# A change to a kernel

A Trainium2 kernel in raw Bass. Each change is traced through the code before it is run; then its result is given, and at the end why.

## The inputs

From the reference program:

~~~python
kernel_name = 'mk_macaron_d1_jaxref_r8_1ba0fc'
_drawn_inputs = setup_inputs
def setup_inputs(seed: int=0):
    np.random.seed(seed)
    _w = jnp.asarray
    def _L0_attn_setup():
        import jax, jax.numpy as jnp
        import numpy as np
        DIM = 128
        HEADS = 16
        DIM_HEAD = 64
        INNER = HEADS * DIM_HEAD
        EPS = 1e-10
        def safe_softmax(s):
            m = jnp.max(s, axis=-1, keepdims=True)
            e = jnp.exp(s - m)
            return e / (jnp.sum(e, axis=-1, keepdims=True) + EPS)
        key = jax.random.key(seed)
        ks = jax.random.split(key, 6)
        B, N = (4, 256)
        x = jax.random.normal(ks[0], (B, N, DIM), dtype=jnp.float32)
        s_in = 1.0 / np.sqrt(DIM)
        s_inner = 1.0 / np.sqrt(INNER)
        Wq = jax.random.uniform(ks[1], (INNER, DIM), jnp.float32, -s_in, s_in)
        Wk = jax.random.uniform(ks[2], (INNER, DIM), jnp.float32, -s_in, s_in)
        Wv = jax.random.uniform(ks[3], (INNER, DIM), jnp.float32, -s_in, s_in)
        Wo = jax.random.uniform(ks[4], (DIM, INNER), jnp.float32, -s_inner, s_inner)
        bo = jax.random.uniform(ks[5], (DIM,), jnp.float32, -s_inner, s_inner)
        return {'x': x, 'Wq': Wq, 'Wk': Wk, 'Wv': Wv, 'Wo': Wo, 'bo': bo}
    _L0_attn_in = _L0_attn_setup()
    def _L0_ffn_setup():
        import jax, jax.numpy as jnp
        import numpy as np
        TOP_K = 8
        key = jax.random.key(seed)
        k0, k1, k2, k3, k4 = jax.random.split(key, 5)
        B, S, D, E, F = (4, 256, 128, 64, 96)
        scale = 0.02
        return {'hidden_states': jax.random.normal(k0, (B, S, D), dtype=jnp.float32), 'gate_w': jax.random.normal(k1, (E, D), dtype=jnp.float32) * scale, 'gate_proj': jax.random.normal(k2, (E, D, F), dtype=jnp.float32) * scale, 'up_proj': jax.random.normal(k3, (E, D, F), dtype=jnp.float32) * scale, 'down_proj': jax.random.normal(k4, (E, F, D), dtype=jnp.float32) * scale}
    _L0_ffn_in = _L0_ffn_setup()
    _d = {'L0_attn_x': _L0_attn_in['x'], 'L0_attn_Wq': _L0_attn_in['Wq'], 'L0_attn_Wk': _L0_attn_in['Wk'], 'L0_attn_Wv': _L0_attn_in['Wv'], 'L0_attn_Wo': _L0_attn_in['Wo'], 'L0_attn_bo': _L0_attn_in['bo'], 'L0_ffn_gate_w': _L0_ffn_in['gate_w'], 'L0_ffn_gate_proj': _L0_ffn_in['gate_proj'], 'L0_ffn_up_proj': _L0_ffn_in['up_proj'], 'L0_ffn_down_proj': _L0_ffn_in['down_proj']}
    _x0 = _d['L0_attn_x']
    _d['L0_attn_x'] = jax.random.normal(jax.random.fold_in(jax.random.key(seed), 1), (16, 256, 128), dtype=_x0.dtype)
    del _x0
    return _d
def setup_inputs(seed=0):
    import zlib
    import numpy as np
    out = dict(_drawn_inputs(seed))
    spreads = {}
    factors = {'L0_attn_Wq': 4.633,
     'L0_attn_Wk': 4.598,
     'L0_attn_bo': 2.804,
     'L0_ffn_gate_w': 8.0,
     'L0_ffn_gate_proj': 8.0,
     'L0_ffn_up_proj': 8.0,
     'L0_ffn_down_proj': 8.0}
    for name, (base, spread) in spreads.items():
        noise = np.random.default_rng([zlib.crc32(name.encode()), seed]).standard_normal(out[name].shape)
        drawn = base * np.exp(spread * noise) if base else spread * noise
        out[name] = jnp.asarray(drawn.astype(out[name].dtype))
    for name, factor in factors.items():
        out[name] = (out[name] * factor).astype(out[name].dtype)
    return out
~~~

## The kernel

This version passes the check below.

~~~python
import concourse.bass as bass
from concourse import mybir
from contextlib import ExitStack
FP32 = mybir.dt.float32
FP32R = mybir.dt.float32r
ALU = mybir.AluOpType
ACT = mybir.ActivationFunctionType
AX = mybir.AxisListType
P = 128
D = 128
BATCH, SEQ = 16, 256
E, F, TOP_K = 64, 96, 8
HEADS, DH = 16, 64
INNER = HEADS * DH
LN_EPS, SOFTMAX_EPS = 1e-5, 1e-10
TILES = BATCH * SEQ // P
BT = 4
NB = BT * P
BLOCKS = TILES // BT
GE = 4
GROUPS = E // GE
FS = P // GE
CPG = F // FS
CHUNKS = GROUPS * CPG
GW = CPG * P
UNROLL = 2
GPL = 2
LAG = 3
PAIR_CHUNKS = UNROLL * CHUNKS
STATS_AT, NORM_AT, TURN_AT, SPLIT_AT, LOGIT_AT, SHIFT_AT = 3, 6, 9, 11, 14, 17
EXP_AT, PROB_AT, TOP_AT, PICK_AT, WEIGHT_AT, WTURN_AT, WCOPY_AT = 19, 22, 25, 28, 31, 34, 36
PAIRS = HEADS // 2
PROB_SLOTS = 4
def macaron_block(nc, x, wq, wk, wv, wo, bo, gate_w, gate_proj, up_proj, down_proj, out):
    x_v = x.rearrange("b (p s) d -> p b (s d)", s=2)
    out_v = out.rearrange("b (p s) d -> p b (s d)", s=2)
    ctx = ExitStack()
    with ctx:
        def sb(name, shape, dt=FP32, scope=ctx):
            return scope.enter_context(nc.sbuf_tensor(name, shape, dt))
        def sem(name):
            return ctx.enter_context(nc.semaphore(name))
        def weight_parts(name, scope=ctx):
            hi = sb(f"{name}_hi", [P, GROUPS, GW], FP32R, scope)
            with nc.sbuf_tensor(f"{name}_raw", [P, GROUPS, GW], FP32) as raw:
                pass
            return raw, hi, sb(f"{name}_lo", [P, GROUPS, GW], FP32R, scope)
        gate_raw, gate_hi, gate_lo = weight_parts("gate")
        up_raw, up_hi, up_lo = weight_parts("up")
        xs = sb("xs", [P, TILES + BT, D])
        ident = sb("ident", [P, P])
        rw = sb("rw", [P, E])
        rw_hi = sb("rw_hi", [P, E], FP32R)
        rw_lo = sb("rw_lo", [P, E], FP32R)
        stats = sb("stats", [P, BT, 6])
        mean_var = sb("mean_var", [P, BT, 2])
        var_eps = sb("var_eps", [P, BT])
        rstd = sb("rstd", [P, BT])
        neg_half = sb("neg_half", [P, BT])
        spare = sb("spare", [P, 1])
        with ExitStack() as ffn_scope:
            def fb(name, shape, dt=FP32):
                return sb(name, shape, dt, ffn_scope)
            down_raw, down_hi, down_lo = weight_parts("down", ffn_scope)
            spread = fb("spread", [P, GROUPS, P], FP32R)
            act_buf = fb("act_buf", [P, 3, NB])
            h_hi = fb("h_hi", [P, LAG, NB], FP32R)
            h_lo = fb("h_lo", [P, LAG, NB], FP32R)
            xnT_hi = fb("xnT_hi", [P, 2, NB], FP32R)
            xnT_lo = fb("xnT_lo", [P, 2, NB], FP32R)
            wT = fb("wT", [P, 2, NB], FP32R)
            rows = fb("rows", [P, BT, D])
            yT = rows[:, :, :].rearrange("p t d -> p (t d)")
            probs = fb("probs", [P, BT, E])
            rest = fb("rest", [P, BT, E])
            best = fb("best", [P, BT, TOP_K])
            col = fb("col", [P, 6, BT])
        with ExitStack() as attn_scope:
            def ab(name, shape, dt=FP32):
                return sb(name, shape, dt, attn_scope)
            w_hi = ab("w_hi", [P, 3, INNER], FP32R)
            w_lo = ab("w_lo", [P, 3, INNER], FP32R)
            wo_s = ab("wo_s", [P, PAIRS, D])
            bias_row = ab("bias_row", [1, D])
            ones_row = ab("ones_row", [1, P])
            qk_hi = ab("qk_hi", [P, PAIRS, 2, SEQ], FP32R)
            qk_lo = ab("qk_lo", [P, PAIRS, 2, SEQ], FP32R)
            v_s = ab("v_s", [P, 2, INNER])
            prob = ab("prob", [P, PROB_SLOTS, 2, SEQ])
            probT = ab("probT", [P, 4, 2, SEQ])
            ctxT = ab("ctxT", [P, 2, SEQ])
            a_rows = ab("a_rows", [P, 2, D])
            a_xnT_hi = ab("a_xnT_hi", [P, SEQ], FP32R)
            a_xnT_lo = ab("a_xnT_lo", [P, SEQ], FP32R)
            neg_max = ab("neg_max", [P, HEADS, 2])
            row_sum = ab("row_sum", [P, HEADS, 2])
            row_inv = ab("row_inv", [P, HEADS, 2])
        bank = [ctx.enter_context(nc.psum_tensor(f"bank{i}", [P, 512], FP32)) for i in range(8)]
        consts = sem("consts")
        first_x_in = sem("first_x_in")
        x_in = sem("x_in")
        x_out = sem("x_out")
        small_in = sem("small_in")
        rw_split = sem("rw_split")
        def feed_forward(block, ph, loads):
            def s(name):
                return sem(f"{name}{ph}")
            NW = len(loads)
            WAYS = [[s(f"weight_in{g}_{m}_") for m in range(NW)] for g in range(GROUPS // GPL)]
            weight_hi, weight_lo = s("weight_hi"), s("weight_lo")
            chain = s("chain")
            var_ready, rstd_ready, xn_ready = s("var_ready"), s("rstd_ready"), s("xn_ready")
            xn_turned, xnT_ready = s("xn_turned"), s("xnT_ready")
            logits_done, shifted, exp_done = s("logits_done"), s("shifted"), s("exp_done")
            weights_ready, weights_turned, wT_ready = s("weights_ready"), s("weights_turned"), s("wT_ready")
            spread_made, spread_done, gate_done, up_done = s("spread_made"), s("spread_done"), s("gate_done"), s("up_done")
            silu_done, scaled, h_done = s("silu_done"), s("scaled"), s("h_done")
            hi_done, lo_done, down_done = s("hi_done"), s("lo_done"), s("down_done")
            yT_done, y_turned, x_added = s("yT_done"), s("y_turned"), s("x_added")
            gate_ps, up_ps, w_ps = bank[0:2], bank[2:5], bank[5]
            y_ps, aux = bank[6], bank[7]
            SPLITS = [(g, m) for g in range(GROUPS) for m in range(NW)]
            EARLY = 2 * NW
            def splits_at(c):
                return [n for n in range(EARLY, len(SPLITS)) if (n - EARLY) * CPG // NW == c]
            def split_count(g, m):
                return SPLITS.index((g, m)) + 1
            def over_pairs(engine, body):
                body(0, True)
                with engine.Fori(1, BLOCKS // UNROLL) as i:
                    body(i, False)
            def positions():
                for c in range(PAIR_CHUNKS):
                    yield c, c // CHUNKS, c % CHUNKS
            def block_before(first, blk, k):
                return k == LAG and not (first and blk == 0)
            @block.sync
            def _(sp):
                if ph == 0:
                    sp.dma_start(xs[:, 0:BT, :].rearrange("p (b s) d -> p b (s d)", s=2), x_v[:, 0:2, :]).then_inc(first_x_in, 16)
                for g in range(GROUPS // GPL):
                    for m, (view, raw, _hi, _lo) in enumerate(loads):
                        some = slice(g * GPL, (g + 1) * GPL)
                        sp.dma_start(raw[:, some, :], view[:, some, :]).then_inc(WAYS[g][m], 16)
                    if ph == 0 and g == 0:
                        sp.dma_start(xs[:, BT:TILES, :].rearrange("p (b s) d -> p b (s d)", s=2), x_v[:, 2:BATCH, :]).then_inc(x_in, 16)
                if ph == 1:
                    with sp.Fori(0, BLOCKS) as i:
                        sp.wait_ge(x_added, i + 1)
                        sp.dma_start(out_v[:, bass.ds(2 * i, 2), :],
                                     xs[:, bass.ds(BT * i, BT), :].rearrange("p (b s) d -> p b (s d)", s=2)).then_inc(x_out, 16)
                    sp.wait_ge(x_out, 16 * BLOCKS)
            @block.gpsimd
            def _(pool):
                if ph == 0:
                    nc.gpsimd.memset(neg_half[:, :], -0.5).then_inc(consts, 1)
                    nc.gpsimd.memset(ident[:, :], 0.0).then_inc(consts, 1)
                    nc.gpsimd.memset(xs[:, TILES:TILES + BT, :], 0.0).then_inc(consts, 1)
                    pool.wait_ge(consts, 3)
                    nc.gpsimd.affine_select(out=ident[:, :], in_=ident[:, :], compare_op=ALU.not_equal, fill=1.0,
                                            base=0, pattern=[[-1, P]], channel_multiplier=1).then_inc(consts, 1)
                def rstd_of(count):
                    pool.wait_ge(var_ready, count)
                    nc.gpsimd.tensor_tensor(rstd[:, :], var_eps[:, :], neg_half[:, :], ALU.pow).then_inc(rstd_ready, 1)
                rstd_of(1)
                nc.gpsimd.memset(spread[:, :, :].bitcast(FP32), 0.0).then_inc(spread_made, 1)
                wide = spread[:, :, :].rearrange("p g (i k) -> p (g i) k", k=FS)
                for n in range(2):
                    pool.wait_ge(spread_made, n + 1)
                    nc.gpsimd.affine_select(out=wide, in_=wide.bitcast(FP32), compare_op=ALU.not_equal, fill=1.0,
                                            base=-E * n, pattern=[[-1, E], [0, FS]], channel_multiplier=1).then_inc(spread_made, 1)
                def body(i, first):
                    for c, blk, k in positions():
                        if k == STATS_AT:
                            rstd_of(i * UNROLL + blk + 2)
                        pool.wait_ge(hi_done, i * PAIR_CHUNKS + c + 1)
                        if not first or c >= LAG:
                            pool.wait_ge(down_done, i * PAIR_CHUNKS + c - LAG + 1)
                        nc.gpsimd.tensor_tensor(h_lo[:, c % LAG, :], act_buf[:, c % 3, :], h_hi[:, c % LAG, :].bitcast(FP32),
                                                ALU.subtract).then_inc(lo_done, 1)
                over_pairs(pool, body)
            @block.scalar
            def _(act):
                if ph == 0:
                    act.dma_start(rw[:, :], gate_w).then_inc(small_in, 16)
                def high_part(n):
                    g, m = SPLITS[n]
                    _view, raw, hi, _lo = loads[m]
                    act.wait_ge(WAYS[g // GPL][m], 16)
                    nc.scalar.activation(hi[:, g, :], raw[:, g, :], ACT.Copy).then_inc(weight_hi, 1)
                def exp_of(count):
                    act.wait_ge(shifted, count)
                    nc.scalar.activation(probs[:, :, :], rest[:, :, :], ACT.Exp).then_inc(exp_done, 1)
                def take_yT(down):
                    act.wait_ge(down_done, down)
                    nc.scalar.activation(yT[:, :], y_ps[:, :], ACT.Copy).then_inc(yT_done, 1)
                for n in range(EARLY):
                    high_part(n)
                exp_of(1)
                def high_h(i, c, reused):
                    act.wait_ge(h_done, i * PAIR_CHUNKS + c + 1)
                    if reused:
                        act.wait_ge(down_done, i * PAIR_CHUNKS + c + 1 - LAG)
                    nc.scalar.activation(h_hi[:, c % LAG, :], act_buf[:, c % 3, :], ACT.Copy).then_inc(hi_done, 1)
                def body(i, first):
                    for c, blk, k in positions():
                        act.wait_ge(gate_done, i * PAIR_CHUNKS + c + 1)
                        if not first or c >= 3:
                            act.wait_ge(lo_done, i * PAIR_CHUNKS + c - 2)
                        nc.scalar.activation(act_buf[:, c % 3, :], gate_ps[c % 2][:, :], ACT.Silu).then_inc(silu_done, 1)
                        if not first or c >= 1:
                            high_h(i, c - 1, not first or c - 1 >= LAG)
                        if first:
                            for n in splits_at(c):
                                high_part(n)
                        if block_before(first, blk, k):
                            take_yT(i * PAIR_CHUNKS + blk * CHUNKS)
                        if k == EXP_AT:
                            exp_of(i * UNROLL + blk + 2)
                over_pairs(act, body)
                high_h(0, BLOCKS * CHUNKS - 1, True)
                take_yT(BLOCKS * CHUNKS)
            @block.tensor
            def _(pe):
                def split_product(ps, hi, lo, m_hi, m_lo, start, stop):
                    nc.tensor.matmul(ps, hi, m_hi, start=start, stop=False)
                    nc.tensor.matmul(ps, hi, m_lo, start=False, stop=False)
                    return nc.tensor.matmul(ps, lo, m_hi, start=False, stop=stop)
                def turn_rows(ready, count, done):
                    pe.wait_ge(ready, count)
                    for t in range(BT):
                        last = nc.tensor.transpose(aux[:, t * P:(t + 1) * P], rows[:, t, :], ident[:, :])
                    last.then_inc(done, 1)
                def logits(count, slot):
                    pe.wait_ge(xnT_ready, count)
                    for t in range(BT):
                        a, b = t * P, (t + 1) * P
                        last = split_product(aux[:, t * E:(t + 1) * E], xnT_hi[:, slot, a:b], xnT_lo[:, slot, a:b],
                                             rw_hi[:, :], rw_lo[:, :], True, True)
                    last.then_inc(logits_done, 1)
                def turn_y(count, routings):
                    pe.wait_ge(yT_done, count)
                    pe.wait_ge(wT_ready, routings)
                    for t in range(BT):
                        last = nc.tensor.transpose(aux[:, t * P:(t + 1) * P], yT[:, t * P:(t + 1) * P], ident[:, :])
                    last.then_inc(y_turned, 1)
                pe.wait_ge(consts, 4)
                if ph == 0:
                    pe.wait_ge(rw_split, 2)
                turn_rows(xn_ready, 1, xn_turned)
                logits(1, 0)
                def split_weights(first, blk, g, m):
                    if first and blk == 0 and (g, m) in SPLITS:
                        pe.wait_ge(weight_lo, split_count(g, m))
                def gate_up(i, c, first):
                    blk, k = c // CHUNKS, c % CHUNKS
                    G, a, b = k // CPG, (k % CPG) * P, (k % CPG + 1) * P
                    if k == 0:
                        pe.wait_ge(xnT_ready, i * UNROLL + blk + 1)
                    if not first or c >= 2:
                        pe.wait_ge(silu_done, i * PAIR_CHUNKS + c - 1)
                    if k % CPG == 0 and NW == 3:
                        split_weights(first, blk, G, 1)
                    split_product(gate_ps[c % 2][:, :], gate_hi[:, G, a:b], gate_lo[:, G, a:b],
                                  xnT_hi[:, blk, :], xnT_lo[:, blk, :], True, True).then_inc(gate_done, 1)
                    if not first or c >= 3:
                        pe.wait_ge(h_done, i * PAIR_CHUNKS + c - 2)
                    split_product(up_ps[c % 3][:, :], up_hi[:, G, a:b], up_lo[:, G, a:b],
                                  xnT_hi[:, blk, :], xnT_lo[:, blk, :], True, True).then_inc(up_done, 1)
                def spread_weights(i, c, first):
                    blk, G = c // CHUNKS, c % CHUNKS // CPG
                    if G == 0:
                        pe.wait_ge(wT_ready, i * UNROLL + blk + 1)
                    if not first or c >= 1:
                        pe.wait_ge(scaled, i * PAIR_CHUNKS + c)
                    nc.tensor.matmul(w_ps[:, :], spread[:, G, :], wT[:, blk, :],
                                     start=True, stop=True).then_inc(spread_done, 1)
                def down(i, d, first, taken):
                    kd = d % CHUNKS
                    G, a, b = kd // CPG, (kd % CPG) * P, (kd % CPG + 1) * P
                    pe.wait_ge(lo_done, i * PAIR_CHUNKS + d + 1)
                    if kd % CPG == 0:
                        split_weights(first, d // CHUNKS, G, NW - 1)
                    if taken is not None:
                        pe.wait_ge(yT_done, taken)
                    split_product(y_ps[:, :], down_hi[:, G, a:b], down_lo[:, G, a:b],
                                  h_hi[:, d % LAG, :], h_lo[:, d % LAG, :], kd == 0, kd == CHUNKS - 1).then_inc(down_done, 1)
                def body(i, first):
                    for c, blk, k in positions():
                        if first and c == 0:
                            for ahead in range(LAG):
                                gate_up(i, ahead, first)
                            turn_rows(weights_ready, 2, weights_turned)
                            pe.wait_ge(spread_made, 3)
                        if not first or c >= LAG:
                            gate_up(i, c, first)
                        if k % CPG == 0:
                            spread_weights(i, c, first)
                        before = i * UNROLL + blk
                        if not first or c >= LAG:
                            down(i, c - LAG, first, before if block_before(first, blk, k) else None)
                        if block_before(first, blk, k):
                            turn_y(before, before + 1)
                        nxt = before + 2
                        if k == TURN_AT:
                            turn_rows(xn_ready, nxt, xn_turned)
                        if k == LOGIT_AT:
                            logits(nxt, 1 - blk)
                        if k == WTURN_AT:
                            turn_rows(weights_ready, 2 * nxt, weights_turned)
                over_pairs(pe, body)
                for d in range(BLOCKS * CHUNKS - LAG, BLOCKS * CHUNKS):
                    down(0, d, False, None)
                turn_y(BLOCKS, BLOCKS + 1)
            @block.vector
            def _(dve):
                if ph == 0:
                    dve.wait_ge(small_in, 16)
                    nc.vector.tensor_copy(rw_hi[:, :], rw[:, :]).then_inc(rw_split, 1)
                    dve.wait_ge(rw_split, 1)
                    nc.vector.tensor_tensor(rw_lo[:, :], rw[:, :], rw_hi[:, :].bitcast(FP32), ALU.subtract).then_inc(rw_split, 1)
                    dve.wait_ge(first_x_in, 16)
                    dve.wait_ge(consts, 4)
                CHAIN = 2 + 5 + 7
                def over_experts(a):
                    return a.unsqueeze(2).broadcast_to([P, BT, E])
                def stage(k, tile0, done, nth, slot):
                    def step(ins, n):
                        ins.then_inc(chain, 1)
                        dve.wait_ge(chain, done + n)
                    if k == STATS_AT:
                        for t in range(BT):
                            last = nc.vector.bn_stats(stats[:, t, :], xs[:, bass.ds(tile0 + t, 1), :].rearrange("p a d -> p (a d)"))
                        step(last, 1)
                        nc.vector.memset(spare[:, :], 0.0)
                        for t in range(BT):
                            last = nc.vector.bn_aggr(mean_var[:, t, :], stats[:, t, :])
                        step(last, 2)
                        nc.vector.tensor_scalar(var_eps[:, :], mean_var[:, :, 1], LN_EPS, None, ALU.add).then_inc(var_ready, 1)
                    if k == NORM_AT:
                        dve.wait_ge(rstd_ready, nth)
                        for t in range(BT):
                            last = nc.vector.tensor_scalar(rows[:, t, :], xs[:, bass.ds(tile0 + t, 1), :].rearrange("p a d -> p (a d)"),
                                                           mean_var[:, t, 0:1], rstd[:, t:t + 1], ALU.subtract, ALU.mult)
                        last.then_inc(xn_ready, 1)
                    if k == SPLIT_AT:
                        dve.wait_ge(xn_turned, nth)
                        step(nc.vector.tensor_copy(xnT_hi[:, slot, :], aux[:, :]), 3)
                        nc.vector.tensor_tensor(xnT_lo[:, slot, :], aux[:, :], xnT_hi[:, slot, :].bitcast(FP32),
                                                ALU.subtract).then_inc(xnT_ready, 1)
                    lg = aux[:, 0:BT * E].rearrange("p (t e) -> p t e", e=E)
                    if k == SHIFT_AT:
                        dve.wait_ge(logits_done, nth)
                        step(nc.vector.tensor_reduce(col[:, 0, :], lg, AX.X, ALU.max), 4)
                        nc.vector.tensor_tensor(rest[:, :, :], lg, over_experts(col[:, 0, :]), ALU.subtract).then_inc(shifted, 1)
                    if k == PROB_AT:
                        dve.wait_ge(exp_done, nth)
                        step(nc.vector.tensor_reduce(col[:, 1, :], probs[:, :, :], AX.X, ALU.add), 5)
                        step(nc.vector.reciprocal(col[:, 2, :], col[:, 1, :]), 6)
                        nc.vector.tensor_tensor(probs[:, :, :], probs[:, :, :], over_experts(col[:, 2, :]), ALU.mult).then_inc(chain, 1)
                    if k == TOP_AT:
                        dve.wait_ge(chain, done + 7)
                        nc.vector.memset(spare[:, :], 0.0)
                        for t in range(BT):
                            last = nc.vector.max(best[:, t, :], probs[:, t, :])
                        last.then_inc(chain, 1)
                    if k == PICK_AT:
                        dve.wait_ge(chain, done + 8)
                        nc.vector.memset(spare[:, :], 0.0)
                        for t in range(BT):
                            last = nc.vector.match_replace(rest[:, t, :], best[:, t, :], probs[:, t, :], -1.0)
                        step(last, 9)
                        step(nc.vector.tensor_reduce(col[:, 3, :], best[:, :, :], AX.X, ALU.add), 10)
                        step(nc.vector.reciprocal(col[:, 4, :], col[:, 3, :]), 11)
                    if k == WEIGHT_AT:
                        step(nc.vector.tensor_scalar(col[:, 5, :], col[:, 4, :], -0.5, None, ALU.mult), 12)
                        step(nc.vector.scalar_tensor_tensor(out=rest[:, :, :], in0=rest[:, :, :], scalar=0.0, in1=probs[:, :, :],
                                                            op0=ALU.max, op1=ALU.subtract), 13)
                        nc.vector.tensor_tensor(probs[:, :, :], rest[:, :, :], over_experts(col[:, 5, :]), ALU.mult).then_inc(chain, 1)
                        dve.wait_ge(chain, done + CHAIN)
                        hi = rows[:, :, 0:E].bitcast(FP32R)
                        nc.vector.tensor_copy(hi, probs[:, :, :]).then_inc(weights_ready, 1)
                        dve.wait_ge(weights_ready, 2 * nth - 1)
                        nc.vector.tensor_tensor(rows[:, :, E:2 * E].bitcast(FP32R), probs[:, :, :], rows[:, :, 0:E],
                                                ALU.subtract).then_inc(weights_ready, 1)
                    if k == WCOPY_AT:
                        dve.wait_ge(weights_turned, nth)
                        nc.vector.tensor_copy(wT[:, slot, :], aux[:, :]).then_inc(wT_ready, 1)
                STAGES = (STATS_AT, NORM_AT, SPLIT_AT, SHIFT_AT, PROB_AT, TOP_AT, PICK_AT, WEIGHT_AT, WCOPY_AT)
                def add_y(count, tile0):
                    dve.wait_ge(y_turned, count)
                    here = xs[:, bass.ds(tile0, BT), :]
                    nc.vector.tensor_tensor(here, here, aux[:, :].rearrange("p (t d) -> p t d", d=D), ALU.add).then_inc(x_added, 1)
                def low_part(n):
                    g, m = SPLITS[n]
                    _view, raw, hi, lo = loads[m]
                    dve.wait_ge(weight_hi, n + 1)
                    nc.vector.tensor_tensor(lo[:, g, :], raw[:, g, :], hi[:, g, :].bitcast(FP32), ALU.subtract).then_inc(weight_lo, 1)
                for k in STAGES:
                    stage(k, 0, 0, 1, 0)
                    if k == NORM_AT and ph == 0:
                        for n in range(2):
                            low_part(n)
                    if k == SPLIT_AT:
                        for n in range(2 if ph == 0 else 0, EARLY):
                            low_part(n)
                if ph == 0:
                    dve.wait_ge(x_in, 16)
                def body(i, first):
                    for c, blk, k in positions():
                        at = i * PAIR_CHUNKS + c + 1
                        buf = act_buf[:, c % 3, :]
                        dve.wait_ge(silu_done, at)
                        if c % CPG == 0:
                            dve.wait_ge(spread_done, i * (PAIR_CHUNKS // CPG) + c // CPG + 1)
                        nc.vector.tensor_tensor(buf, buf, w_ps[:, :], ALU.mult).then_inc(scaled, 1)
                        dve.wait_ge(scaled, at)
                        dve.wait_ge(up_done, at)
                        nc.vector.tensor_tensor(buf, buf, up_ps[c % 3][:, :], ALU.mult).then_inc(h_done, 1)
                        if first:
                            for n in splits_at(c):
                                low_part(n)
                        before = i * UNROLL + blk
                        if k in STAGES:
                            stage(k, (before + 1) * BT, (before + 1) * CHAIN, before + 2, 1 - blk)
                        if block_before(first, blk, k):
                            add_y(before, (before - 1) * BT)
                over_pairs(dve, body)
                add_y(BLOCKS, (BLOCKS - 1) * BT)
        def attention(block):
            qkv_in, wo_in, ones_made = [sem(f"w{m}_in") for m in "qkv"], sem("wo_in"), sem("ones_made")
            w_hi_done, w_lo_done, qk_hi_done, projected = sem("w_hi_done"), sem("w_lo_done"), sem("qk_hi_done"), sem("projected")
            chain, var_ready, rstd_ready, xn_ready = sem("a_chain"), sem("a_var_ready"), sem("a_rstd_ready"), sem("a_xn_ready")
            xn_turned, xnT_hi_done, xnT_ready, unit_done = sem("a_xn_turned"), sem("a_xnT_hi_done"), sem("a_xnT_ready"), sem("unit_done")
            unit_taken = sem("unit_taken")
            scores_done, max_done, exp_done, sum_ready, inv_ready, scaled = (
                sem("scores_done"), sem("max_done"), sem("a_exp_done"), sem("sum_ready"), sem("inv_ready"), sem("a_scaled"))
            prob_turned, probT_ready, context_done, ctxT_ready = (sem("prob_turned"), sem("probT_ready"),
                                                                  sem("context_done"), sem("ctxT_ready"))
            added = sem("a_added")
            turn_ps, unit_ps, ctx_ps, out_ps = bank[4:8]
            UNITS = [("qk", 0), ("qk", 1), ("qk", 2), ("v", (0, 0)), ("qk", 3), ("qk", 4), ("v", (1, 0)), ("qk", 5),
                     ("v", (0, 1)), ("qk", 6), ("v", (1, 1)), ("qk", 7)]
            NU = len(UNITS)
            LATE = 8
            EVEN, ODD = range(2)
            UNIT_AT = {(2, ODD): 0, (3, ODD): 1, (4, ODD): 2, (5, EVEN): 3, (5, ODD): 4, (6, ODD): 5, (7, EVEN): 6, (7, ODD): 7,
                       (0, EVEN): 8, (0, ODD): 9, (1, EVEN): 10, (1, ODD): 11}
            AHEAD = 4
            EXP_AHEAD = 3
            SCALED_AHEAD = 2
            w_staged = [prob[:, 0:2, :, :].rearrange("p a b c -> p (a b c)"), prob[:, 2:4, :, :].rearrange("p a b c -> p (a b c)"),
                        probT[:, 0:2, :, :].rearrange("p a b c -> p (a b c)")]
            W_SCALE = [DH ** -0.5, 1.0, 1.0]
            def unit_bank(u, first):
                return turn_ps if first and u % 2 else unit_ps
            def score_ps(h):
                return bank[h % 4]
            def first_batch(n):
                return isinstance(n, int) and n == 0
            def exists(n):
                return not isinstance(n, int) or n < BATCH
            def unit_at(n, t, place):
                if (t, place) not in UNIT_AT:
                    return []
                u = UNIT_AT[t, place]
                made_for = n if u >= LATE else n + 1
                return [(made_for, u)] if exists(made_for) else []
            def all_steps(engine, step):
                def body(b):
                    for t in range(2, PAIRS):
                        step(b, t, None)
                    for t in range(2):
                        step(b + 1, t, b)
                for t in range(2):
                    step(0, t, None)
                with engine.Fori(0, BATCH - 1) as b:
                    body(b)
                body(BATCH - 1)
            def later(b, h):
                return (b, h) if h < HEADS else (b + 1, h - HEADS)
            @block.sync
            def _(sp):
                for a, b, arrived in zip(w_staged, (wq, wk, wv), qkv_in):
                    sp.dma_start(a, b).then_inc(arrived, 16)
                sp.dma_start(wo_s[:, :, :], wo).then_inc(wo_in, 16)
                sp.dma_start(bias_row[:, :], bo).then_inc(wo_in, 16)
            @block.gpsimd
            def _(pool):
                nc.gpsimd.memset(ones_row[:, :], 1.0).then_inc(ones_made, 1)
                def rstd_of(n):
                    pool.wait_ge(var_ready, n + 1)
                    nc.gpsimd.tensor_tensor(rstd[:, 0:2], var_eps[:, 0:2], neg_half[:, 0:2], ALU.pow).then_inc(rstd_ready, 1)
                rstd_of(0)
                rstd_of(1)
                with pool.Fori(0, BATCH - 1) as b:
                    rstd_of(b + 2)
            @block.tensor
            def _(pe):
                def turn_xn(n, first):
                    pe.wait_ge(xn_ready, n + 1)
                    if not first:
                        pe.wait_ge(unit_taken, n * NU)
                    for s in range(2):
                        last = nc.tensor.transpose(unit_ps[:, s * P:(s + 1) * P], a_rows[:, s, :], ident[:, :])
                    last.then_inc(xn_turned, 1)
                def unit(n, u, first=False):
                    what, w = UNITS[u]
                    unit_ps = unit_bank(u, first)
                    if u == 0:
                        pe.wait_ge(xnT_ready, n + 1)
                    elif first:
                        if u >= 2:
                            pe.wait_ge(unit_taken, u - 1)
                    else:
                        pe.wait_ge(unit_taken, n * NU + u)
                    if what == "v":
                        s, half = w
                        if first:
                            pe.wait_ge(w_lo_done, 3)
                        a, b = slice(s * P, (s + 1) * P), slice(half * 512, (half + 1) * 512)
                        for n_part, (m_x, m_w) in enumerate(((a_xnT_hi, w_hi), (a_xnT_hi, w_lo), (a_xnT_lo, w_hi))):
                            last = nc.tensor.matmul(unit_ps[:, :], m_x[:, a], m_w[:, 2, b], start=(n_part == 0), stop=(n_part == 2))
                    else:
                        a = slice(w * P, (w + 1) * P)
                        for m in range(2):
                            for n_part, (m_w, m_x) in enumerate(((w_hi, a_xnT_hi), (w_hi, a_xnT_lo), (w_lo, a_xnT_hi))):
                                last = nc.tensor.matmul(unit_ps[:, m * SEQ:(m + 1) * SEQ], m_w[:, m, a], m_x[:, :],
                                                        start=(n_part == 0), stop=(n_part == 2))
                    last.then_inc(unit_done, 1)
                def scores(n, p):
                    pe.wait_ge(unit_taken, n * NU + UNITS.index(("qk", p)) + 1)
                    if p >= 2 or not first_batch(n):
                        pe.wait_ge(exp_done, n * HEADS + 2 * p - 2)
                    for qt in range(2):
                        for n_part, (m_q, m_k) in enumerate(((qk_hi, qk_hi), (qk_hi, qk_lo), (qk_lo, qk_hi))):
                            for hh in range(2):
                                r = slice(DH * hh, DH * hh + DH)
                                last = nc.tensor.matmul(score_ps(2 * p + hh)[:, qt * SEQ:(qt + 1) * SEQ],
                                                        m_q[r, p, 0, qt * P:(qt + 1) * P], m_k[r, p, 1, :],
                                                        start=(n_part == 0), stop=(n_part == 2))
                    last.then_inc(scores_done, 1)
                def turn(b, h):
                    pe.wait_ge(scaled, b * HEADS + h + 1)
                    if h >= 1 or not first_batch(b):
                        pe.wait_ge(probT_ready, b * HEADS + h)
                    for kt in range(2):
                        for qt in range(2):
                            last = nc.tensor.transpose(turn_ps[:, kt * SEQ + qt * P:kt * SEQ + (qt + 1) * P],
                                                       prob[:, h % PROB_SLOTS, qt, kt * P:(kt + 1) * P], ident[:, :])
                    last.then_inc(prob_turned, 1)
                def context(b, p):
                    pe.wait_ge(probT_ready, b * HEADS + 2 * p + 2)
                    if p >= 1 or not first_batch(b):
                        pe.wait_ge(ctxT_ready, b * PAIRS + p)
                    for kt in range(2):
                        for hh in range(2):
                            r, h = DH * hh, 2 * p + hh
                            last = nc.tensor.matmul(ctx_ps[r:r + DH, 0:SEQ], v_s[:, kt, h * DH:(h + 1) * DH],
                                                    probT[:, h % 4, kt, :], start=(kt == 0), stop=(kt == 1))
                    last.then_inc(context_done, 1)
                def project(b, p):
                    pe.wait_ge(ctxT_ready, b * PAIRS + p + 1)
                    if p == 0:
                        nc.tensor.matmul(out_ps[:, 0:2 * D].rearrange("p (s d) -> p s d", d=D), ones_row[:, :],
                                         bias_row[:, :].unsqueeze(1).broadcast_to([1, 2, D]), start=True, stop=False)
                    for s in range(2):
                        last = nc.tensor.matmul(out_ps[:, s * D:(s + 1) * D], ctxT[:, p % 2, s * P:(s + 1) * P], wo_s[:, p, :],
                                                start=False, stop=(p == PAIRS - 1 and s == 1))
                    last.then_inc(projected, 1)
                turn_xn(0, True)
                pe.wait_ge(w_lo_done, 2)
                for u in range(LATE):
                    unit(0, u, True)
                    if u in (1, 2):
                        scores(0, u - 1)
                pe.wait_ge(unit_taken, LATE)
                pe.wait_ge(wo_in, 32)
                pe.wait_ge(ones_made, 1)
                def step(n, t, before):
                    if exists(n):
                        turn(n, 2 * t)
                    whose, pair = (n, t - 1) if t >= 1 else (before, PAIRS - 1)
                    made = whose is not None and exists(whose)
                    if made:
                        context(whose, pair)
                    if exists(n):
                        for unit_of in unit_at(n, t, EVEN):
                            unit(*unit_of)
                        if t == 2 and exists(n + 1):
                            turn_xn(n + 1, False)
                        m, h = later(n, 2 * t + AHEAD)
                        if exists(m):
                            scores(m, h // 2)
                        turn(n, 2 * t + 1)
                        for unit_of in unit_at(n, t, ODD):
                            unit(*unit_of)
                    if made:
                        project(whose, pair)
                all_steps(pe, step)
            @block.scalar
            def _(act):
                def take_unit(n, u, first=False):
                    what, w = UNITS[u]
                    act.wait_ge(unit_done, n * NU + u + 1)
                    if what == "qk":
                        nc.scalar.activation(qk_hi[:, w, :, :].rearrange("p a q -> p (a q)"), unit_bank(u, first)[:, :],
                                             ACT.Copy).then_inc(qk_hi_done, 1)
                    else:
                        s, half = w
                        if first:
                            act.wait_ge(unit_taken, u)
                        nc.scalar.activation(v_s[:, s, half * 512:(half + 1) * 512], unit_bank(u, first)[:, :],
                                             ACT.Copy).then_inc(unit_taken, 1)
                def exps(n, h):
                    act.wait_ge(max_done, n * HEADS + h + 1)
                    if h >= PROB_SLOTS or not first_batch(n):
                        act.wait_ge(prob_turned, n * HEADS + h + 1 - PROB_SLOTS)
                    for qt in range(2):
                        last = nc.scalar.activation(prob[:, h % PROB_SLOTS, qt, :], score_ps(h)[:, qt * SEQ:(qt + 1) * SEQ], ACT.Exp,
                                                    bias=neg_max[:, h, qt:qt + 1], accum_out=row_sum[:, h, qt:qt + 1])
                    last.then_inc(exp_done, 1)
                def take_turned(b, h):
                    act.wait_ge(prob_turned, b * HEADS + h + 1)
                    if h >= 4 or not first_batch(b):
                        act.wait_ge(context_done, b * PAIRS + (h - 4) // 2 + 1)
                    nc.scalar.activation(probT[:, h % 4, :, :].rearrange("p k q -> p (k q)"), turn_ps[:, :],
                                         ACT.Copy).then_inc(probT_ready, 1)
                def high_w(m):
                    act.wait_ge(qkv_in[m], 16)
                    nc.scalar.activation(w_hi[:, m, :], w_staged[m], ACT.Copy, scale=W_SCALE[m]).then_inc(w_hi_done, 1)
                high_w(0)
                high_w(1)
                for u in range(LATE):
                    take_unit(0, u, True)
                    if u == 1:
                        high_w(2)
                    if 2 <= u < 2 + EXP_AHEAD:
                        exps(0, u - 2)
                def step(n, t, before):
                    if not exists(n):
                        return
                    for place in (EVEN, ODD):
                        take_turned(n, 2 * t + place)
                        for unit_of in unit_at(n, t, place):
                            take_unit(*unit_of)
                        m, h = later(n, 2 * t + place + EXP_AHEAD)
                        if exists(m):
                            exps(m, h)
                all_steps(act, step)
            @block.vector
            def _(dve):
                CHAIN = 2
                def row(n, s):
                    return xs[:, bass.ds(2 * n + s, 1), :].rearrange("p a d -> p (a d)")
                def normalise(n, part):
                    if part == 0:
                        for s in range(2):
                            last = nc.vector.bn_stats(stats[:, s, :], row(n, s))
                        last.then_inc(chain, 1)
                        dve.wait_ge(chain, n * CHAIN + 1)
                        nc.vector.memset(spare[:, :], 0.0)
                        for s in range(2):
                            last = nc.vector.bn_aggr(mean_var[:, s, :], stats[:, s, :])
                        last.then_inc(chain, 1)
                        dve.wait_ge(chain, n * CHAIN + 2)
                        nc.vector.tensor_scalar(var_eps[:, 0:2], mean_var[:, 0:2, 1], LN_EPS, None, ALU.add).then_inc(var_ready, 1)
                    else:
                        dve.wait_ge(rstd_ready, n + 1)
                        for s in range(2):
                            last = nc.vector.tensor_scalar(a_rows[:, s, :], row(n, s), mean_var[:, s, 0:1], rstd[:, s:s + 1],
                                                           ALU.subtract, ALU.mult)
                        last.then_inc(xn_ready, 1)
                def take_xn(n):
                    dve.wait_ge(xn_turned, n + 1)
                    nc.vector.tensor_copy(a_xnT_hi[:, :], unit_ps[:, 0:SEQ]).then_inc(xnT_hi_done, 1)
                    dve.wait_ge(xnT_hi_done, n + 1)
                    nc.vector.tensor_tensor(a_xnT_lo[:, :], unit_ps[:, 0:SEQ], a_xnT_hi[:, :].bitcast(FP32),
                                            ALU.subtract).then_inc(xnT_ready, 1)
                def low_w(m):
                    dve.wait_ge(w_hi_done, m + 1)
                    nc.vector.scalar_tensor_tensor(out=w_lo[:, m, :], in0=w_staged[m], scalar=W_SCALE[m],
                                                   in1=w_hi[:, m, :].bitcast(FP32), op0=ALU.mult, op1=ALU.subtract).then_inc(w_lo_done, 1)
                def low_qk(n, p, first=False):
                    dve.wait_ge(qk_hi_done, n * PAIRS + p + 1)
                    nc.vector.tensor_tensor(qk_lo[:, p, :, :].rearrange("p a q -> p (a q)"),
                                            unit_bank(UNITS.index(("qk", p)), first)[:, :],
                                            qk_hi[:, p, :, :].rearrange("p a q -> p (a q)").bitcast(FP32),
                                            ALU.subtract).then_inc(unit_taken, 1)
                def maxes(n, h):
                    dve.wait_ge(scores_done, n * PAIRS + h // 2 + 1)
                    nc.vector.tensor_reduce(neg_max[:, h, :], score_ps(h)[:, :].rearrange("p (t k) -> p t k", k=SEQ),
                                            AX.X, ALU.max, negate=True).then_inc(max_done, 1)
                def scale(n, h):
                    dve.wait_ge(exp_done, n * HEADS + h + 1)
                    nc.vector.tensor_scalar(row_inv[:, h, :], row_sum[:, h, :], SOFTMAX_EPS, None, ALU.add).then_inc(sum_ready, 1)
                    dve.wait_ge(sum_ready, n * HEADS + h + 1)
                    nc.vector.reciprocal(row_inv[:, h, :], row_inv[:, h, :]).then_inc(inv_ready, 1)
                    dve.wait_ge(inv_ready, n * HEADS + h + 1)
                    for qt in range(2):
                        last = nc.vector.tensor_scalar(prob[:, h % PROB_SLOTS, qt, :], prob[:, h % PROB_SLOTS, qt, :], row_inv[:, h, qt:qt + 1],
                                                       None, ALU.mult)
                    last.then_inc(scaled, 1)
                def take_context(b, p):
                    dve.wait_ge(context_done, b * PAIRS + p + 1)
                    if p >= 2:
                        dve.wait_ge(projected, b * PAIRS + p - 1)
                    nc.vector.tensor_copy(ctxT[:, p % 2, :], ctx_ps[:, 0:SEQ]).then_inc(ctxT_ready, 1)
                normalise(0, 0)
                normalise(0, 1)
                take_xn(0)
                low_w(0)
                low_w(1)
                for u in range(LATE):
                    if UNITS[u][0] == "qk":
                        low_qk(0, UNITS[u][1], True)
                    if u == 1:
                        low_w(2)
                    if u in (1, 2):
                        maxes(0, 2 * u - 2)
                        maxes(0, 2 * u - 1)
                normalise(1, 0)
                for h in range(SCALED_AHEAD):
                    scale(0, h)
                normalise(1, 1)
                def step(n, t, before):
                    if t == 1 and before is not None:
                        dve.wait_ge(projected, before * PAIRS + PAIRS)
                        here = xs[:, bass.ds(2 * before, 2), :]
                        nc.vector.tensor_tensor(here, here, out_ps[:, 0:2 * D].rearrange("p (s d) -> p s d", d=D),
                                                ALU.add).then_inc(added, 1)
                    if t >= 1 and exists(n):
                        take_context(n, t - 1)
                    elif t == 0 and before is not None:
                        take_context(before, PAIRS - 1)
                    if t == 2 and exists(n + 1):
                        take_xn(n + 1)
                    for place in (EVEN, ODD):
                        m, h = later(n, 2 * t + place + SCALED_AHEAD)
                        if exists(m):
                            scale(m, h)
                        for unit_n, u in unit_at(n, t, place):
                            if UNITS[u][0] == "qk":
                                low_qk(unit_n, UNITS[u][1])
                        m, h = later(n, 2 * t + place + AHEAD)
                        if exists(m):
                            maxes(m, h)
                    if t in (3, 5) and exists(n + 2):
                        normalise(n + 2, (t - 3) // 2)
                all_steps(dve, step)
        with nc.Block() as block:
            feed_forward(block, 0, [(gate_proj, gate_raw, gate_hi, gate_lo), (up_proj, up_raw, up_hi, up_lo),
                                     (down_proj, down_raw, down_hi, down_lo)])
        with nc.Block() as block:
            attention(block)
        with nc.Block() as block:
            feed_forward(block, 1, [(down_proj, down_raw, down_hi, down_lo)])
_SHAPE = (16, 256, 128)
def kernel(**inputs):
    import numpy as _np
    import concourse.bacc as _bacc
    from concourse import mybir as _mybir
    from concourse.bass_utils import run_bass_kernel_spmd as _run
    a = {k[3:]: _np.asarray(v) for k, v in inputs.items()}
    def columns(w):
        w = w.reshape(GROUPS, GE, D, CPG, FS).transpose(2, 0, 3, 1, 4)
        return w.reshape(D, GROUPS, GW)
    down = a["ffn_down_proj"].reshape(GROUPS, GE, CPG, FS, D).transpose(1, 3, 0, 2, 4).reshape(P, GROUPS, GW)
    laid = {
        "x": a["attn_x"],
        "wq": a["attn_Wq"].T, "wk": a["attn_Wk"].T, "wv": a["attn_Wv"].T,
        "wo": a["attn_Wo"].T.reshape(PAIRS, P, D).transpose(1, 0, 2),
        "bo": a["attn_bo"].reshape(1, D),
        "gate_w": a["ffn_gate_w"].T,
        "gate_proj": columns(a["ffn_gate_proj"]), "up_proj": columns(a["ffn_up_proj"]), "down_proj": down,
    }
    nc = _bacc.Bacc("TRN2", target_bir_lowering=False, num_devices=1)
    arrays, args = {}, {}
    for name, v in laid.items():
        arrays[f"in_{name}"] = v = _np.ascontiguousarray(v)
        args[name] = nc.dram_tensor(f"in_{name}", v.shape, _mybir.dt.from_np(v.dtype), kind="ExternalInput").ap()
    args["out"] = nc.dram_tensor("out_x", _SHAPE, _mybir.dt.float32, kind="ExternalOutput").ap()
    macaron_block(nc, **args)
    r = _run(nc, [arrays], core_ids=[0])
    return r.results[0]["out_x"]
~~~

## The check

Each version is built for the chip and then run in the instruction-level simulator with its race detector on. The run must end, and the outputs must be finite and agree with the reference within bounds. A version can fail by a data race, a semaphore race, a deadlock, NaN or inf, wrong values, a read of memory that it has not written, or a refusal by the build. The simulator fills memory that was never written with NaN and refuses most reads of bytes that still belong to an earlier tile. The race detector takes semaphore waits and drains, with what follows from them, as order. Queue order serves between TensorE's matmuls and transposes, except in the row-tile case below; on another engine it does not order a compute instruction's write after an earlier compute instruction's read, whatever the distance. It also counts as data races, when nothing orders them, two engines on one PSUM bank and 32-partition quadrant, reads included; two matmuls from different row tiles of one tiling mode into one bank and quadrant; and two Pool instructions in which different Q7 cores both read or both write the same 16 partitions, the cores being counted from each operand's start partition. A wait on an engine's compute instruction covers its earlier compute instructions. Most reads of SBUF or PSUM bytes last written under another tensor's name are refused, padding included.

## Change 1, to the kernel above

~~~diff
--- before.py
+++ after.py
@@ -27,8 +27,8 @@
 GPL = 2
 LAG = 3
 PAIR_CHUNKS = UNROLL * CHUNKS
-STATS_AT, NORM_AT, TURN_AT, SPLIT_AT, LOGIT_AT, SHIFT_AT = 3, 6, 9, 11, 14, 17
-EXP_AT, PROB_AT, TOP_AT, PICK_AT, WEIGHT_AT, WTURN_AT, WCOPY_AT = 19, 22, 25, 28, 31, 34, 36
+STATS_AT, NORM_AT, TURN_AT, SPLIT_AT, LOGIT_AT, SHIFT_AT = 3, 6, 9, 12, 15, 18
+EXP_AT, PROB_AT, TOP_AT, PICK_AT, WEIGHT_AT, WTURN_AT, WCOPY_AT = 20, 24, 27, 30, 33, 36, 39
 PAIRS = HEADS // 2
 PROB_SLOTS = 4
 def macaron_block(nc, x, wq, wk, wv, wo, bo, gate_w, gate_proj, up_proj, down_proj, out):
@@ -92,6 +92,7 @@
             a_rows = ab("a_rows", [P, 2, D])
             a_xnT_hi = ab("a_xnT_hi", [P, SEQ], FP32R)
             a_xnT_lo = ab("a_xnT_lo", [P, SEQ], FP32R)
+            unused = ab("unused", [P, 1])
             neg_max = ab("neg_max", [P, HEADS, 2])
             row_sum = ab("row_sum", [P, HEADS, 2])
             row_inv = ab("row_inv", [P, HEADS, 2])
@@ -204,6 +205,8 @@
                     nc.scalar.activation(h_hi[:, c % LAG, :], act_buf[:, c % 3, :], ACT.Copy).then_inc(hi_done, 1)
                 def body(i, first):
                     for c, blk, k in positions():
+                        if block_before(first, blk, k):
+                            take_yT(i * PAIR_CHUNKS + blk * CHUNKS)
                         act.wait_ge(gate_done, i * PAIR_CHUNKS + c + 1)
                         if not first or c >= 3:
                             act.wait_ge(lo_done, i * PAIR_CHUNKS + c - 2)
@@ -213,8 +216,6 @@
                         if first:
                             for n in splits_at(c):
                                 high_part(n)
-                        if block_before(first, blk, k):
-                            take_yT(i * PAIR_CHUNKS + blk * CHUNKS)
                         if k == EXP_AT:
                             exp_of(i * UNROLL + blk + 2)
                 over_pairs(act, body)
@@ -629,6 +630,7 @@
                 def high_w(m):
                     act.wait_ge(qkv_in[m], 16)
                     nc.scalar.activation(w_hi[:, m, :], w_staged[m], ACT.Copy, scale=W_SCALE[m]).then_inc(w_hi_done, 1)
+                nc.scalar.activation(unused[:, :], neg_half[:, 0:1], ACT.Exp)
                 high_w(0)
                 high_w(1)
                 for u in range(LATE):
@@ -719,10 +721,14 @@
                     if u in (1, 2):
                         maxes(0, 2 * u - 2)
                         maxes(0, 2 * u - 1)
-                normalise(1, 0)
-                for h in range(SCALED_AHEAD):
-                    scale(0, h)
-                normalise(1, 1)
+                    if u == 3:
+                        normalise(1, 0)
+                    if u == 4:
+                        scale(0, 0)
+                    if u == 5:
+                        scale(0, 1)
+                    if u == 6:
+                        normalise(1, 1)
                 def step(n, t, before):
                     if t == 1 and before is not None:
                         dve.wait_ge(projected, before * PAIRS + PAIRS)
~~~

### Trace

1. The diff, in order.
- Stage constants: SPLIT 11→12, LOGIT 14→15, SHIFT 17→18, EXP 19→20, PROB 22→24, TOP 25→27, PICK 28→30, WEIGHT 31→33, WTURN 34→36, WCOPY 36→39. Touched: `aux` (bank 7), `rows`, `probs`, `rest`, `xnT_*`, `wT`.
- New SBUF tensor `unused` [P,1] in the attention scope.
- `take_yT` moves from the tail to the head of the scalar body's chunk. Touched: `y_ps` (bank 6), `yT`/`rows`, `down_done`, `yT_done`.
- A new ScalarE Exp from `neg_half[:, 0:1]` to `unused`.
- In the attention prologue on VectorE, `normalise(1, 0)`, `scale(0, 0)`, `scale(0, 1)`, `normalise(1, 1)` move inside the unit loop, at u = 3, 4, 5, 6.

2. Constants: FS=32, CPG=3, CHUNKS=48, PAIR_CHUNKS=96, BLOCKS=8. All positions are below 48. VectorE stage order remains 3, 6, 12, 18, 24, 27, 30, 33, 39, so the `chain` values 1..14 per block come in the old order.

3. Does any stage now wait for a later position? With i=0, blk=0:
- PE at c=9 waits `xn_ready` 2, from VectorE c=6.
- VectorE c=12 waits `xn_turned` 2, from PE c=9.
- PE c=15 waits `xnT_ready` 2, from VectorE c=12. PE's own `gate_up(15)` needs `h_done` 13, also c=12.
- VectorE c=18 waits `logits_done` 2, from PE c=15.
- ScalarE c=20 waits `shifted` 2, from c=18. Its `high_h` there already needs `h_done` 20 from c=19.
- VectorE c=24 waits `exp_done` 2, from ScalarE c=20.
- PE c=36 waits `weights_ready` 4, from VectorE c=33.
- VectorE c=39 waits `weights_turned` 2, from PE c=36.
- PE c=48 waits `wT_ready` 2, from c=39.
Each producer is at an earlier chunk, and each chunk's VectorE work needs only `up_done`/`silu_done` of its own chunk, which PE issues at or before that chunk. No cycle.

4. Is `aux` overwritten early?
- Turned rows at 9 follow `xn_ready`, which VectorE raises after `add_y` at 3.
- Logits at 15 follow `xnT_ready`, the second reader of the turned rows.
- Turned weights at 36 follow `weights_ready`, raised after the subtraction at 18.
- `turn_y` at the next block's k=3 waits `pe.wait_ge(wT_ready, routings)`, with routings = before+1 = 2 at c=51, raised by the copy at 39.
Every reuse is covered. The engines also stay apart on bank 7 as the PSUM bank rule of the Trainium skill asks, reads included.

5. `rows`, `probs`, `xnT`, `wT`. `rows` is rewritten with weights at 33 after `xn_turned` was waited at 12. `xnT[1-blk]` is written at 12 after `xn_turned`, which covers PE's previous block on that slot. `wT[1-blk]` is written at 39 after `weights_turned`, with the same cover. ScalarE writes `probs` at 20 after `shifted`, later on VectorE than the previous block's last reads of `probs` at 33. Closed.

6. Last block, i=3, blk=1: the stages work on tile (7+1)*4 = 32, the padding `xs[:, 32:36]`, with nth=9. PE's final `turn_y(8, 9)` waits `wT_ready` 9, which is prologue 1 plus 8 stage runs. It is met.

7. Can the earlier `take_yT` hang? At c=51 it waits `down_done` 48, before `silu(51)`. PE issues `down(47)` at c=50, after `gate_up(50)`, which waits `silu_done` 49 and `h_done` 48. `down(47)` waits `lo_done` 48, for which Pool needs `hi_done` 48, issued by ScalarE at c=48. All of this precedes ScalarE's c=51. VectorE supplies `h_done` 48 at c=47. None of it needs `silu_done` 52, so there is no cycle. For i=1, blk=0 the wait is `down_done` 96 at c=3, satisfied by `down(i, -1)` at PE c=2 with the same margin.

8. Did the removed position supply an order? `take_yT` reads bank 6; PE's next write, `down(48)`, waits `yT_done` 1. It writes `rows`, whose last readers were PE's weight transposes at c=36, and VectorE's use of `rows` at 33, which PE waited for. `down_done` 48 comes after both on PE. VectorE rewrites `rows` at k=6 only after `add_y` waited `y_turned`. The old preceding `gate_done` wait guarded only `gate_ps` and still stands before Silu. The count is 7 body calls plus the last one, giving 8, matching `turn_y(BLOCKS, ...)`.

9. Space, attention side, small tensors rounded to 32 bytes.
Outer: four weight parts 98304, xs 18432, ident 512, three router tensors 768, small ones 96+32*5=256; total 118272.
Attention: w 24576, wo_s 4096, bias and ones 1024, qk 32768, v_s 8192, prob 8192, probT 8192, ctxT 2048, a_rows 1024, a_xnT 2048, three [16,2] 384; total 92544.
Sum 210816, and 210848 with `unused`. The limit of about 208 KiB the Trainium skill gives for SBUF is 212992. It fits by about 2 KiB.

10. The new activation. `neg_half` was fully memset by Pool in block 0, and ScalarE reads it in a later Block under the same name; nothing rewrites it. Both operands are fp32 SBUF [128,1], legal on ScalarE. The result exp(-0.5) is finite and nobody reads it. The bytes under `unused` are those of `best` in the feed-forward scope. In phase 1 `best` is written by `max` before it is read, and Block boundaries separate the uses. `neg_max`, `row_sum`, `row_inv` move by some bytes and are each written before being read. No semaphore moves, since the instruction increments none.

11. `normalise(1, 0)` at u=3. `chain` goes to 3, then 4, matching n*CHAIN+1 and +2. Does it overwrite `mean_var` while the tensor_scalar of `normalise(0, 1)` still reads it, given that the check does not take VectorE queue order for that? `take_xn(0)` waited `xn_turned` 1, and PE waited `xn_ready` 1 first, so that read is finished. `var_eps` was read by Pool before `rstd_ready` 1, already waited. `rstd` is rewritten by Pool only after `var_ready` 2. `spare` is rewritten after the `chain` 3 wait. Closed.

12. `scale(0, 0)` at u=4 waits `exp_done` 1, and `scale(0, 1)` at u=5 waits 2. ScalarE issues these at its u=2 and u=3. They need `max_done` 1 and 2, from VectorE u=1. ScalarE's `take_unit(0, 3)` waits `unit_taken` 3, from VectorE u=2. Thus VectorE at u=4 waits only for things fed by its u≤2. PE's `unit(0, 6)` waits `unit_taken` 5, raised by `low_qk` at u=4 before the scale. No hang.

13. `unit_taken` has two incrementing engines. Unit 6 is a v unit with `act.wait_ge(unit_taken, 6)`; VectorE raises 6 at u=5. The next VectorE increment (u=7) waits `qk_hi_done` 6, issued by ScalarE after its unit-6 copy. The sequence stays ordered.

14. `prob` slots 0 and 1 held staged Wq. `low_w(0)` read them before `w_lo_done`, which PE waited before the scores whose `scores_done` VectorE has waited for. The in-place scale follows `exp_done`. PE's `turn(0, 0)` now may find `scaled` 1 early, yet it writes `turn_ps`, used by unit 7. The line `pe.wait_ge(unit_taken, LATE)` comes before it and covers both readers of unit 7.

15. `normalise(1, 1)` at u=6 waits `rstd_ready` 2, which Pool gives after `var_ready` 2 from u=3. `a_rows` was last read by `turn_xn(0)`, covered by `xn_turned` 1. The next rewrite of `mean_var`, by `normalise(2, 0)` at t=3, follows `take_xn(1)` at t=2, whose wait reaches through PE to `xn_ready` 2.

16. Weighing: no fault is found. The arithmetic is unchanged and every shifted access keeps a semaphore path. The riskiest change is the earlier `take_yT`, closed by `act.wait_ge(down_done, down)` together with PE's `yT_done` wait before `down(48)`. Next is the early `scale`, closed by `pe.wait_ge(unit_taken, LATE)`. The forecast is a pass.

Verdict before the run: it passes the check (chance of passing: 96 in 100).

### Result

The version passed the check.

## Why change 1 passed

A near version failed with a data race:

~~~text
RaceCondition: Single-core race (core 0)
WRITE(spare) without proper synchronization with prior op WRITE(spare) which is Activation instruction #835, but this WRITE is only synchronized with Activation instructions through #834.
Prior Instruction I-7916 : ACT Activation out=[dt.float32@spare_set:[[1, 128], [1, 1]]] in=[dt.float32@spare_set:[[1, 128], [1, 1]], 0, 1, 0] func=ActivationFunctionType.Exp 
Current Instruction I-8297 : DVE Memset wait:S[a_chain]>=1 out=[dt.float32@spare_set:[[1, 128], [1, 1]]] mode=Const constant=0 
~~~

From that version to this one:

~~~diff
--- before.py
+++ after.py
@@ -93,4 +93,5 @@
             a_xnT_hi = ab("a_xnT_hi", [P, SEQ], FP32R)
             a_xnT_lo = ab("a_xnT_lo", [P, SEQ], FP32R)
+            unused = ab("unused", [P, 1])
             neg_max = ab("neg_max", [P, HEADS, 2])
             row_sum = ab("row_sum", [P, HEADS, 2])
@@ -630,5 +631,5 @@
                     act.wait_ge(qkv_in[m], 16)
                     nc.scalar.activation(w_hi[:, m, :], w_staged[m], ACT.Copy, scale=W_SCALE[m]).then_inc(w_hi_done, 1)
-                nc.scalar.activation(spare[:, :], spare[:, :], ACT.Exp)
+                nc.scalar.activation(unused[:, :], neg_half[:, 0:1], ACT.Exp)
                 high_w(0)
                 high_w(1)
~~~

Among the changes, the added ScalarE Exp is the place the near version shows breaking. It increments no semaphore, so no other engine may touch its output bytes unordered, nor write its input bytes unordered. In the passing version it is `nc.scalar.activation(unused[:, :], neg_half[:, 0:1], ACT.Exp)`. Nothing else names `unused`. `neg_half` is written once, by Pool in the first Block, and only read afterwards.

The near version used `spare` for both operands. In attention, `normalise(0, 0)` on VectorE runs `nc.vector.memset(spare[:, :], 0.0)` after `dve.wait_ge(chain, n * CHAIN + 1)`, that is `a_chain` at 1. VectorE increments that semaphore itself, and no earlier attention wait there is on ScalarE. The message says the same: the memset waits `S[a_chain]>=1`, is synchronized with Activation only through #834, and the Exp is #835.

The deciding rule comes from the check's statement and the message: two engines writing the same bytes need a semaphore path.

The other edits keep their paths: `act.wait_ge(down_done, down)` goes with `take_yT`, each shifted stage keeps its own wait, and the moved `scale` calls wait on `exp_done`.

On a chip. No chip run of this version is shown, and a pass in the simulator leaves that open.

The trace in hindsight. The forecast was right. Step 10 decided the exposed place: it found who writes `neg_half`, that nothing rewrites it, and that nobody reads the result. Its claim that `unused` lies over `best` recounts: both start 92160 bytes into their scope.

Step 3 is false where it says "each chunk's VectorE work needs only `up_done`/`silu_done` of its own chunk". At `c % CPG == 0` it also waits `spread_done`, and in the first body `low_part` waits `weight_hi`. PE issues that matmul, and ScalarE that high part, in the same chunk, so its conclusion stands.

Step 16 calls the earlier `take_yT` "the riskiest change"; the run of the near version points to the operands of the Exp instead. The pass settles the doubts about space, stage order and the early `scale` calls for this check.

To carry over. When an instruction that signals nothing is added on one engine, such as a dummy activation, check that its output is touched by no other engine unordered and its input is not rewritten unordered. A scratch tensor like `spare` that another engine clears is not free.
